# A change to a kernel

A Trainium2 kernel in raw Bass. Each change is traced through the code before it is run; then its result is given, and at the end why.

## The inputs

The reference program's inputs, by name, type and shape:

~~~text
x: float32 [8, 256, 128]
ctx_512: float32 [8, 64, 64]
g_xattn: float32 [1]
g_ffn: float32 [1]
L0_xattn_Wk: float32 [128, 128]
L0_xattn_bk: float32 [128]
L0_xattn_Wq: float32 [128, 128]
L0_xattn_bq: float32 [128]
L0_xattn_Wv: float32 [128, 128]
L0_xattn_bv: float32 [128]
L0_xattn_Wck: float32 [64, 128]
L0_xattn_bck: float32 [128]
L0_xattn_Wcq: float32 [128, 128]
L0_xattn_bcq: float32 [128]
L0_xattn_Wcv: float32 [64, 128]
L0_xattn_bcv: float32 [128]
L0_xattn_Wp: float32 [128, 128]
L0_xattn_bp: float32 [128]
L0_ffn_Wr: float32 [128, 8]
L0_ffn_br: float32 [8]
L0_ffn_ln_g: float32 [128]
L0_ffn_ln_b: float32 [128]
L0_ffn_W1: float32 [8, 128, 512]
L0_ffn_b1: float32 [8, 512]
L0_ffn_W2: float32 [8, 512, 128]
L0_ffn_b2: float32 [8, 128]
~~~

## The kernel

This version passes the check below. Parts that the changes do not touch are left out, as marked.

~~~python
from contextlib import ExitStack
import concourse.bass as bass
from concourse import mybir
ALU = mybir.AluOpType
ACT = mybir.ActivationFunctionType
AX_X = mybir.AxisListType.X
F32 = mybir.dt.float32
BF16 = mybir.dt.bfloat16
I32 = mybir.dt.int32
U32 = mybir.dt.uint32
P = 128
B = 8
T = 256
# ... lines 14 to 19 left out
E = 8
# ... lines 21 to 39 left out
NRT = 16
def build(nc, a, out):
    nchunk = 4
    CT = 4
    with ExitStack() as ctx:
# ... lines 45 to 53 left out
        def pb(i, n=1):
            return ps_all[:, 512 * i:512 * (i + n)]
# ... lines 56 to 73 left out
        before = sb("before", [P, P], BF16)
# ... lines 75 to 151 left out
        fill = sb("fill", [P, E])
        fill_i = sb("fill_i", [P, E], I32)
        pos = sb("pos", [P, 2, E])
# ... lines 155 to 167 left out
        at = [0]
# ... lines 169 to 178 left out
        s_stand_sp = sem("sp_wait_stands_alone")
# ... lines 180 to 208 left out
        s_pw = [sem(f"pieces_written_{c}") for c in range(4)]
# ... lines 210 to 214 left out
        s_ldq = sem("queries_loaded")
        s_ldk = sem("keys_loaded")
        s_ones = sem("ones_made")
        s_kone = [sem("shift_rows_of_first_keys_written"), sem("shift_rows_of_keys_written")]
        s_s = sem("scores_ready")
        s_red = sem("scores_reduced")
# ... lines 221 to 223 left out
        s_n2 = sem("shift2_done")
        s_mw = sem("shift_written")
        s_mr = sem("shift_rows_loaded")
        s_stt = sem("scoresT_ready")
# ... lines 228 to 235 left out
        s_yn = sem("heads_normalised")
        s_y = sem("y_summed")
        s_yt = sem("y_transposed")
        s_yts = sem("yT_copied")
        s_xb = sem("x_plus_bias")
        s_att = sem("attention_projected")
        s_x1 = sem("x1_done")
# ... lines 243 to 252 left out
        s_lg = sem("logits_done")
        s_xn = sem("expert_input_done")
        s_rt = sem("routing_step")
        s_ge = sem("gate_exp_done")
        s_rkp = sem("ranks_counted")
# ... lines 258 to 268 left out
        s_hTc = sem("hidden_activated")
        s_yp = sem("expert_output_projected")
        s_yc = sem("expert_output_biased")
# ... lines 272 to 282 stand in the diff
                   (rpack[:], a["rpack"].partition_broadcast(P)),
                   (ctx_sb[:], a["ctx"].rearrange("(t p) c -> p t c", p=P))]
        NLD = 3
# ... lines 286 to 291 left out
        def _(sp):
            for c in range(nchunk):
# ... lines 294 to 299 left out
            for ty in range(2):
                sp.dma_start(q_scr[:, ty, SHIFT:QROWS, :].rearrange("b r t -> r b t"),
                             zrows[0:R].unsqueeze(1).to_broadcast([R, B, NP * T])).then_inc(s_init, 16)
# ... lines 303 to 309 left out
            def write_pieces(c):
                for j in range(3):
                    sp.wait_ge(s_p3, 3 * c + j + 1)
                    for bb in range(2):
                        b = 2 * c + bb
                        dst = k_scr[b] if j == 1 else q_scr[b, j // 2, 0:SHIFT]
                        sp.dma_start(dst.rearrange("(i r) (n t) -> (r n) i t", i=3, n=NP),
                                     piece[c % 2][:, j, :, bb * T:(bb + 1) * T]).then_inc(s_pw[c], 16)
            def load(b):
                if not isinstance(b, int) or b >= 1:
                    sp.wait_ge(s_ldq, 16 * NLD * b)
                    sp.sem_inc(s_stand_sp, 1)
                    sp.wait_ge(s_ldk, 32 * NLD * b)
                    sp.sem_inc(s_stand_sp, 1)
                for run in KRUNS:
                    for h in range(2):
                        sp.dma_start(K[run[0] + h:run[0] + run[2]:2, bass.ds(b % RING, 1), h, :, :]
                                     .rearrange("r o n t -> r (o n t)"),
                                     k_scr[bass.ds(b, 1), run[1] + h:run[1] + run[2]:2].rearrange("o r t -> r (o t)")
                                     ).then_inc(s_ldk, 16)
                for run in QRUNS:
                    sp.dma_start(QQ[run[0]:run[0] + run[2], bass.ds(b % RING, 1)].rearrange("r o y n t -> r (o y) (n t)"),
                                 q_scr[bass.ds(b, 1), :, run[1]:run[1] + run[2], :]
                                 .rearrange("o y r t -> r (o y) t")).then_inc(s_ldq, 16)
            def shifts(hf, b, half):
                sp.wait_ge(s_n2, hf + 1)
                sp.sem_inc(s_stand_sp, 1)
                sp.dma_start(m_scr[bass.ds(hf, 1)].rearrange("o i r q -> r (o i) q"), shift[:]).then_inc(s_mw, 16)
                sp.wait_ge(s_mw, 16 * (hf + 1))
                sp.sem_inc(s_stand_sp, 1)
                sp.dma_start(QQ[SHIFT:SHIFT + 2 * NS, bass.ds(b % RING, 1), :, 4 * half:4 * half + 4, :]
                             .rearrange("i o y n t -> i (o y) (n t)"),
                             m_scr[bass.ds(hf, 1)].rearrange("o i (h y r) q -> (o i h) y (r q)", h=2, y=2)
                             ).then_inc(s_mr, 16)
                sp.wait_ge(s_mr, 16 * (hf + 1))
                sp.sem_inc(s_stand_sp, 1)
            def shift_rows(slots, done):
                for h in range(2):
                    sp.dma_start(K[SHIFT + h:SHIFT + 2 * NS:2, slots, h, :, :].rearrange("r s n t -> r s (n t)"),
                                 orows[0:NS].unsqueeze(1).to_broadcast([NS, slots.stop - slots.start, NP * T])
# ... lines 350 to 352 left out
            shift_rows(slice(0, 1), s_kone[0])
# ... lines 354 to 356 left out
            sp.wait_ge(s_pw[0], 16 * 6)
            load(0)
            load_context_keys()
            write_pieces(1)
            write_pieces(2)
# ... lines 362 to 389 stand in the diff
            sp.wait_ge(s_stt, 8 * B)
            sp.dma_start(kflat[:, 0:E * (F + C)], a["bpack"].partition_broadcast(P)).then_inc(s_eb, 16)
            dead_slots(sp, range(E // 2))
            def load_block(j, v):
                if not isinstance(j, int) or j >= U:
                    sp.wait_ge(s_yc, 2 * (j - U) + 2)
                    sp.sem_inc(s_stand_sp, 1)
# ... lines 397 to 405 left out
            with sp.Fori(1, NBLK // U) as i:
# ... lines 407 to 411 left out
        def _(pool):
# ... lines 413 to 419 left out
            pool.affine_select(out=ident[:], in_=ident[:], compare_op=ALU.not_equal, fill=1.0, base=0,
                               pattern=[[-1, P]], channel_multiplier=1).then_inc(s_cst, 1)
            pool.affine_select(out=causal[:], in_=causal[:], compare_op=ALU.is_ge, fill=NEG, base=0,
                               pattern=[[-1, P]], channel_multiplier=1).then_inc(s_cst, 1)
            pool.affine_select(out=before[:], in_=before[:], compare_op=ALU.is_gt, fill=0.0, base=0,
# ... lines 425 to 436 left out
            for c in range(nchunk):
                if c == 0:
                    pool.memset(flat[:, 0:NP * T // 2], 0.0).then_inc(s_zero, 1)
# ... lines 440 to 446 left out
                for j in range(3):
                    last = 0 if j == 1 else 2
                    pool.wait_ge(s_p2b, 3 * c + j + 1)
                    if j == 0 and c >= 2:
                        pool.wait_ge(s_pw[c - 2], 16 * 6)
# ... lines 452 to 475 left out
            def v_blocks(hf, b, half):
                if not isinstance(hf, int) or hf >= 2:
                    pool.wait_ge(s_pv, hf - 1)
                    pool.sem_inc(s_stand_pool, 1)
# ... lines 480 to 482 left out
            def select(b, k):
                pool.wait_ge(s_exp, 8 * b + k + 1)
                pool.sem_inc(s_stand_pool, 1)
# ... lines 486 to 488 left out
            def y_sum(hf, half):
                pool.wait_ge(s_yn, hf + 1)
                if half == 0 and (not isinstance(hf, int) or hf >= 2):
                    pool.wait_ge(s_yt, bass_half(hf))
                pool.tensor_tensor(y_sb[:, :, 64 * half:64 * half + 64], yn[:, 0], yn[:, 1], ALU.add).then_inc(s_y, 1)
            def bass_half(hf):
                return hf // 2
            def ffn_norm(b):
# ... lines 497 to 500 left out
                if not isinstance(b, int) or b >= 1:
# ... lines 502 to 506 left out
                pool.tensor_tensor(rs[:, 1, :], rs[:, 1, :], eps2[:], ALU.add).then_inc(s_zr, 1)
                pool.wait_ge(s_zr, n0 + 4)
                pool.tensor_tensor(rs[:, 1, :], rs[:, 1, :], half_neg[:, 0:2], ALU.pow).then_inc(s_zr, 1)
            def record(b):
                pool.wait_ge(s_xn, 2 * b + 2)
                pool.sem_inc(s_stand_pool, 1)
                pool.tensor_copy(rcd[:, buf(b), :, C:2 * C], x_sb[:, bass.ds(2 * b, 2), :]).then_inc(s_xc, 1)
            def scatter(b):
                pool.wait_ge(s_xc, b + 1)
                pool.sem_inc(s_stand_pool, 1)
                pool.wait_ge(s_rt, NRT * b + NRT)
                pool.sem_inc(s_stand_pool, 1)
                for t in range(2):
                    pool.indirect_dma_start(out=xs_scr, out_offset=bass.IndirectOffsetOnAxis(
                        ap=slot[:, buf(b), t:t + 1].bitcast(U32), axis=0), in_=rcd[:, buf(b), t, :], in_offset=None
                        ).then_inc(s_sc[buf(b)], 16)
            def body(b, prev3, prev2, prev, cur):
# ... lines 524 to 530 stand in the diff
                            v_blocks(2 * b, b, 0)
# ... lines 532 to 538 stand in the diff
                    if prev:
                        if k == 3:
                            y_sum(2 * b - 1, 1)
                        if k == 4:
                            if not isinstance(b, int) or b >= 2:
                                pool.wait_ge(s_x1, b - 1)
                            pool.sem_inc(s_stand_pool, 1)
                            pool.tensor_tensor(
                                xb[:], x_sb[:, bass.ds(2 * b - 2, 2), :],
                                att_bias[:].unsqueeze(1).to_broadcast([P, 2, C]), ALU.add).then_inc(s_xb, 1)
            pool.wait_ge(s_zero, 10)
            pool.wait_ge(s_v, nchunk)
            pool.wait_ge(s_vc, 2)
            body(0, False, False, False, True)
            pool.wait_ge(s_abias, 1)
            body(1, False, False, True, True)
            body(2, False, True, True, True)
            with pool.Fori(3, B) as b:
                body(b, True, True, True, True)
            body(B, True, True, True, False)
            body(B + 1, True, True, False, False)
            body(B + 2, True, False, False, False)
            def write_out(j, v):
                pool.wait_ge(s_yc, 2 * j + 2)
                pool.sem_inc(s_stand_pool, 1)
                pool.indirect_dma_start(out=out, out_offset=bass.IndirectOffsetOnAxis(
                    ap=yg[v][:, C:C + 1].bitcast(U32), axis=0), in_=yg[v][:, 0:C], in_offset=None,
                    bounds_check=B * T - 1, oob_is_err=False).then_inc(s_yw[v], 16)
            with pool.Fori(0, NBLK // U) as i:
# ... lines 568 to 574 left out
        def _(act):
# ... lines 576 to 588 left out
            for c in range(nchunk):
                if c >= 2:
                    act.wait_ge(s_pw[c - 2], 16 * 6)
                for j in range(3):
# ... lines 593 to 600 left out
                    if j == 1 and c < nchunk - 1:
# ... lines 602 to 608 left out
            def exp(b, k):
                act.wait_ge(s_stt, 8 * b + k + 1)
                if not isinstance(b, int) or b >= 1:
                    act.wait_ge(s_pv, 2 * b - 1 + k // 4)
                act.activation(probs[:, k, :], pb(2 + 2 * (k % 2), 2), ACT.Exp).then_inc(s_exp, 1)
            def vc_blocks(hf, b, half):
                if not isinstance(hf, int) or hf >= 2:
# ... lines 616 to 622 left out
            def shift1(hf):
                act.wait_ge(s_mt, hf + 1)
                if not isinstance(hf, int) or hf >= 1:
                    act.wait_ge(s_mw, 16 * hf)
                act.activation(shift[:, 0, :], pb(7)[0:32, 0:P], ACT.Copy, scale=-1.0).then_inc(s_n1, 1)
            def o_copy(hf):
                act.wait_ge(s_pv, hf + 1)
                if not isinstance(hf, int) or hf >= 1:
                    act.wait_ge(s_ot, hf)
                act.copy(o_sb[:], pb(6)).then_inc(s_osb, 1)
            def yT_copy(b):
                act.wait_ge(s_yt, b + 1)
                act.copy(yT[:], pb(7)[:, 0:T]).then_inc(s_yts, 1)
# ... lines 636 to 642 stand in the diff
                            vc_blocks(2 * b, b, 0)
# ... lines 644 to 661 stand in the diff
                        xn_norm(b - 2)
            def xn_norm(b):
                act.wait_ge(s_zr, 5 * b + 5)
                if isinstance(b, int) and b == B - 1:
                    act.wait_ge(s_sc[0], 32 * (b - 1))
                elif not isinstance(b, int) or 1 <= b < B - 2:
# ... lines 668 to 671 left out
            def gate_exp(b):
                act.wait_ge(s_rt, NRT * b + 2)
                act.activation(work[:], work[:], ACT.Exp).then_inc(s_ge, 1)
# ... lines 675 to 681 stand in the diff
            with act.Fori(3, 7) as b:
                body(b, True, True, True, True)
            body(7, True, True, True, False)
            body(8, True, True, False, False)
            body(9, True, False, False, False)
            dead_slots(act, range(E // 2, E))
            def block_T(j, v):
                act.wait_ge(s_gT, j + 1)
                if not isinstance(j, int) or j >= 2:
                    act.wait_ge(s_h, j - 1)
                act.activation(xnT[v], pb(6 + v)[:, 0:P], ACT.Identity, bias=ln_b, scale=ln_g).then_inc(s_gTc, 1)
            def hidden_T(j, v):
                act.wait_ge(s_hT, j + 1)
                if not isinstance(j, int) or j >= 2:
# ... lines 696 to 705 left out
            with act.Fori(1, NBLK // U) as i:
# ... lines 707 to 712 left out
        def _(dve):
            def stats(c):
# ... lines 715 to 724 left out
                dve.tensor_scalar(rstd[:, sl], mv[:, sl, 1], EPS, None, ALU.add).then_inc(s_st, 1)
# ... lines 726 to 734 left out
            def split(c, parts=range(3)):
                for j in parts:
                    at = 3 * c + j
                    first = 2 if j == 1 else 0
                    dve.wait_ge(s_full, at + 1)
                    if c:
                        dve.wait_ge(s_p3, at - 2)
                    dve.tensor_tensor(rest[:, j, :], full[:, j, :], piece[c % 2][:, j, first, :],
                                      ALU.subtract).then_inc(s_p2, 1)
                    dve.wait_ge(s_p2, at + 1)
                    if j == 0 and c >= 2:
                        dve.wait_ge(s_pw[c - 2], 16 * 6)
                    dve.tensor_copy(piece[c % 2][:, j, 1, :], rest[:, j, :]).then_inc(s_p2b, 1)
# ... lines 748 to 755 left out
            dve.tensor_tensor(bvs[:], bv_col[:, 0:1], bv_col[:, 1:2], ALU.add).then_inc(s_bvs, 1)
# ... lines 757 to 762 left out
            for c in range(nchunk):
# ... lines 764 to 778 left out
                if c == 1:
# ... lines 780 to 782 left out
                    dve.tensor_tensor(att_bias[:], pb(7)[:, 0:C], bp_bc, ALU.add).then_inc(s_abias, 1)
                if c == 2:
                    dve.wait_ge(s_kcl, 16 * 3)
                    for h in range(2):
                        dve.tensor_scalar(Kc[:, :, h, :], Kc0.rearrange("p (n t) -> p n t", t=TC),
                                          own_rows[:, h:h + 1], one_rows[:, h:h + 1], ALU.mult,
                                          ALU.add).then_inc(s_kcpad, 1)
            def reduce(hf, j):
                g = 4 * hf + j
                at = score_banks(hf, j)[0]
                for i in range(2):
                    dve.wait_ge(s_s, 2 * g + i + 1)
                    dve.tensor_reduce(top[:, j, 8 * i:8 * i + 8], pb(at[i]).rearrange("p (g k) -> p g k", k=64), AX_X,
                                      ALU.max).then_inc(s_red, 1)
            def maxima(hf):
                Mv = M[:, 0:32].rearrange("p (h y n u) -> p y h n u", y=2, h=2, n=4)
                dve.wait_ge(s_red, 8 * hf + 8)
                if not isinstance(hf, int) or hf >= 1:
                    dve.wait_ge(s_mt, hf)
                dve.tensor_reduce(Mv[:, 0, :, :, 1].rearrange("p h n -> p n h"),
                                  top[:, :, 0:8].rearrange("p n (h g) -> p n h g", h=2), AX_X, ALU.max).then_inc(s_m, 1)
                dve.tensor_reduce(Mv[:, 0, :, :, 0].rearrange("p h n -> p n h"),
                                  top[:, :, 8:12].rearrange("p n (h g) -> p n h g", h=2), AX_X, ALU.max).then_inc(s_m, 1)
                for u in range(2):
                    dve.tensor_copy(Mv[:, 1, :, :, u].rearrange("p h n -> p n h"),
                                    top[:, :, 12 + 2 * u:14 + 2 * u]).then_inc(s_m, 1)
                dve.wait_ge(s_m, 4 * hf + 4)
            def shift2(hf):
                dve.wait_ge(s_n1, hf + 1)
                dve.scalar_tensor_tensor(out=shift[:, 1, :], in0=pb(7)[0:32, 0:P], scalar=-1.0,
                                         in1=shift[:, 0, :], op0=ALU.mult, op1=ALU.subtract).then_inc(s_n2, 1)
            def normalise(hf):
                O = pb(7).rearrange("p (g r) -> p g r", r=16)
                dve.wait_ge(s_ot, hf + 1)
                dve.reciprocal(rec[:], O[:, :, 8]).then_inc(s_rec, 1)
                dve.wait_ge(s_rec, hf + 1)
                if not isinstance(hf, int) or hf >= 1:
                    dve.wait_ge(s_y, hf)
                dve.tensor_tensor(yn[:].rearrange("p y u (g d) -> p (y u g) d", d=D), O[:, :, 0:8],
                                  rec[:].unsqueeze(2).to_broadcast([P, 32, D]), ALU.mult).then_inc(s_yn, 1)
            def x1(b):
                dve.wait_ge(s_att, b + 1)
                dve.wait_ge(s_xb, b + 1)
                dve.tensor_tensor(x_sb[:, bass.ds(2 * b, 2), :], pb(7)[:, 0:2 * C]
                                  .rearrange("p (u c) -> p u c", u=2), xb[:], ALU.add).then_inc(s_x1, 1)
            def ffn_stats(b):
                at = 3 * b
                dve.wait_ge(s_x1, b + 1)
# ... lines 831 to 833 left out
                dve.wait_ge(s_zst, at + 1)
                dve.sem_inc(s_stand_dve, 1)
# ... lines 836 to 838 left out
                dve.wait_ge(s_zst, at + 2)
                dve.tensor_scalar(rs[:, 0, :], mvz[:, :, 1], EPS, None, ALU.add).then_inc(s_zst, 1)
            def z_norm(b):
                dve.wait_ge(s_zr, 5 * b + 1)
                if not isinstance(b, int) or b >= 1:
# ... lines 844 to 847 left out
            def logits(b):
                dve.wait_ge(s_lgp, b + 1)
                dve.tensor_tensor(logit[:],
                                  pb(7)[:, 0:2 * E].rearrange("p (t e) -> p t e", t=2),
                                  br_bc.unsqueeze(1).to_broadcast([P, 2, E]), ALU.add).then_inc(s_lg, 1)
            two = lambda v: v.unsqueeze(1).to_broadcast([P, 2, E])
            each = lambda v: v.unsqueeze(2).to_broadcast([P, 2, E])
            def choose(b, n):
                at = NRT * b
                if n == 1:
                    dve.wait_ge(s_lg, b + 1)
                    dve.tensor_reduce(top1[:], logit[:], AX_X, ALU.max).then_inc(s_rt, 1)
                if n == 2:
                    dve.wait_ge(s_rt, at + 1)
                    dve.tensor_tensor(work[:], logit[:], each(top1[:]), ALU.subtract).then_inc(s_rt, 1)
                if n == 3:
                    dve.wait_ge(s_rt, at + 1)
                    dve.tensor_tensor(ties[:], logit[:], each(top1[:]), ALU.is_equal).then_inc(s_rt, 1)
                if n == 4:
                    dve.wait_ge(s_rt, at + 3)
                    dve.tensor_tensor(ties[:], ties[:], two(desc[:]), ALU.mult).then_inc(s_rt, 1)
                if n == 5:
                    dve.wait_ge(s_rt, at + 4)
                    dve.tensor_reduce(last[:], ties[:], AX_X, ALU.max).then_inc(s_rt, 1)
                if n == 6:
                    dve.wait_ge(s_rt, at + 5)
                    dve.tensor_tensor(onehot[:], two(desc[:]), each(last[:]), ALU.is_equal).then_inc(s_rt, 1)
            def place(b, n):
                at = NRT * b
                if n == 7:
                    dve.wait_ge(s_ge, b + 1)
                    dve.tensor_reduce(gate[:], work[:], AX_X, ALU.add).then_inc(s_rt, 1)
                if n == 8:
                    dve.wait_ge(s_rt, at + 7)
                    dve.reciprocal(gate[:], gate[:]).then_inc(s_rt, 1)
                if n == 9:
                    dve.wait_ge(s_rt, at + 8)
                    if isinstance(b, int) and b != B - 2:
                        dve.wait_ge(s_xn, 2 * b + 2)
                    dve.tensor_scalar(rcd[:, buf(b), :, 2 * C], gate[:], tanh_g[:, 1:2], None, ALU.mult).then_inc(s_rt, 1)
                if n == 10:
                    dve.wait_ge(s_rkp, b + 1)
                    dve.tensor_tensor(pos[:], pb(7)[:, P:P + 2 * E].rearrange("p (t e) -> p t e", t=2), two(fill[:]),
                                      ALU.add).then_inc(s_rt, 1)
                if n == 11:
                    dve.wait_ge(s_rt, at + 10)
                    dve.tensor_tensor(fill[:], fill[:], pb(7)[:, P + 2 * E:P + 3 * E], ALU.add).then_inc(s_rt, 1)
                if n == 12:
                    dve.wait_ge(s_rt, at + 10)
                    dve.tensor_tensor(pos[:], pos[:], onehot[:], ALU.mult).then_inc(s_rt, 1)
                if n == 13:
                    dve.wait_ge(s_rt, at + 12)
                    dve.tensor_reduce(slot_f[:], pos[:], AX_X, ALU.add).then_inc(s_rt, 1)
                if n == 14:
                    dve.tensor_copy(rcd[:, buf(b), :, 2 * C + 1].bitcast(I32), tok[:]).then_inc(s_rt, 1)
                if n == 15:
                    dve.wait_ge(s_rt, at + 14)
                    dve.tensor_scalar(tok[:], tok[:], float(T), None, ALU.add).then_inc(s_rt, 1)
# ... lines 906 to 949 stand in the diff
            dve.tensor_copy(region[:], region_i[:]).then_inc(s_pre, 1)
            dve.tensor_copy(fill[:], region_i[:]).then_inc(s_pre, 1)
            dve.tensor_scalar(iota_p[:], iota[:], float(P), None, ALU.mult).then_inc(s_pre, 1)
            dve.wait_ge(s_pre, 5)
# ... lines 954 to 963 stand in the diff
            step = [NRT * B]
            def did(ins):
                step[0] += 1
                ins.then_inc(s_rt, 1)
                dve.wait_ge(s_rt, step[0])
            dve.tensor_copy(fill_i[:], fill[:]).then_inc(s_slot, 1)
            did(dve.tensor_tensor(count[:], fill[:], region[:], ALU.subtract))
            did(dve.tensor_tensor(over[:], count[:].unsqueeze(2).to_broadcast([P, E, NT]),
                                  iota_p[:, 0:NT].unsqueeze(1).to_broadcast([P, E, NT]), ALU.is_gt))
            did(dve.tensor_reduce(nblk[:], over[:], AX_X, ALU.add))
            a_, b_ = nblk, nb[0]
            for sh in (1, 2, 4):
                dve.tensor_copy(b_[:, 0:sh], a_[:, 0:sh]).then_inc(s_rt, 1)
                step[0] += 1
                did(dve.tensor_tensor(b_[:, sh:E], a_[:, sh:E], a_[:, 0:E - sh], ALU.add))
# ... lines 979 to 981 left out
            did(dve.tensor_reduce(own_f[:], passed[:], AX_X, ALU.add))
            did(dve.tensor_scalar(own_f[:], own_f[:], float(E - 1), None, ALU.min))
            did(dve.tensor_copy(owner[:], own_f[:]))
            did(dve.tensor_scalar(jump[:], nblk[:], -float(P), float(STRIDE), ALU.mult, ALU.add))
            did(dve.tensor_tensor(passed[:], passed[:], jump[:].unsqueeze(1).to_broadcast([P, NBLK, E]), ALU.mult))
            did(dve.tensor_reduce(row_f[:], passed[:], AX_X, ALU.add))
            did(dve.tensor_tensor(row_f[:], row_f[:], iota_p[:, 0:NBLK], ALU.add))
            did(dve.tensor_scalar(row_f[:], row_f[:], float(E * STRIDE), None, ALU.min))
            dve.tensor_copy(row_i[:], row_f[:]).then_inc(s_slot, 1)
            def bias1(j, n):
                e = dve.value_load(owner[0:1, bass.ds(j, 1)], min_val=0, max_val=E - 1)
                dve.wait_ge(s_h, j + 1)
                if not isinstance(j, int) or j >= 2:
                    dve.wait_ge(s_hT, j - 1)
                dve.tensor_tensor(hid[n % 2], pb(n % 2), b1_bc[:, bass.ds(e, 1), :].rearrange("p o f -> p (o f)"),
                                  ALU.add).then_inc(s_hc, 1)
            def bias2(j, v, turn):
                e = dve.value_load(owner[0:1, bass.ds(j, 1)], min_val=0, max_val=E - 1)
                dve.wait_ge(s_yp, j + 1)
                dve.tensor_tensor(yb[v % 2], pb(4 + v % 2)[:, 0:C], b2_bc[:, bass.ds(e, 1), :]
                                  .rearrange("p o f -> p (o f)"), ALU.add).then_inc(s_yb, 1)
# ... lines 1003 to 1006 left out
                dve.scalar_tensor_tensor(out=yg[v][:, 0:C], in0=yb[v % 2], scalar=rx[v][:, 2 * C:2 * C + 1],
                                         in1=rx[v][:, C:2 * C], op0=ALU.mult, op1=ALU.add).then_inc(s_yc, 1)
# ... lines 1009 to 1026 left out
        def _(pe):
# ... lines 1028 to 1069 left out
            def pass1(hf, b, half, j):
                hp = 4 * half + j
                at, before_it = score_banks(hf, j)
                slot = bass.ds(b % RING, 1)
                k2 = K[:, slot, :, hp].rearrange("p o h t -> p (o h) t")
                q2 = QQ[:, slot, 0, hp].rearrange("p o t -> p (o t)")
                qc2 = QQ[:, slot, 1, hp].rearrange("p o t -> p (o t)")
                kc2 = Kc[:, bass.ds(hp * B + b, 1)].rearrange("p o h t -> p (o h t)")
                mask = causal[:].unsqueeze(1).to_broadcast([P, 2, P])
                b0, b1 = pb(at[0]), pb(at[1])
                if before_it is not None:
                    pe.wait_ge(s_red, 2 * before_it + 1)
                pe.matmul(b0, q2[:, P:T], k2, start=True, stop=True)
                pe.matmul(b0.rearrange("p (h t) -> p h t", h=2)[:, :, P:T], ident_bf[:], mask, start=False, stop=True,
                          skip_group_check=True).then_inc(s_s, 1)
                if before_it is not None:
                    pe.wait_ge(s_red, 2 * before_it + 2)
                pe.matmul(b1[:, 0:256], q2[:, 0:P], k2[:, :, 0:P], start=True, stop=False)
                pe.matmul(b1[:, 0:256].rearrange("p (h t) -> p h t", h=2), ident_bf[:], mask, start=False, stop=True)
                pe.matmul(b1[:, 256:384], qc2[:, 0:P], kc2, start=True, stop=True)
                pe.matmul(b1[:, 384:512], qc2[:, P:T], kc2, start=True, stop=True).then_inc(s_s, 1)
            def pass2(b, k):
                g = 8 * b + k
# ... lines 1093 to 1099 stand in the diff
                k2 = K[:, slot, :, k].rearrange("p o h t -> p (o h) t")
                q2 = QQ[:, slot, 0, k].rearrange("p o t -> p (o t)")
                qc2 = QQ[:, slot, 1, k].rearrange("p o t -> p (o t)")
                b0, b1 = pb(2 + 2 * (k % 2)), pb(3 + 2 * (k % 2))
                for hh in range(2):
                    pe.matmul(b0[:, T * hh:T * hh + T], k2[:, hh, 0:P], q2, start=True, stop=True)
                    pe.matmul(b1[:, T * hh:T * hh + P], k2[:, hh, P:T], q2[:, P:T], start=True, stop=True)
                pe.matmul(b1.rearrange("p (g q) -> p g q", q=256)[:, :, P:256], Kc[:, bass.ds(k * B + b, 1)].rearrange("p o h t -> p (o h t)"),
                          qc2.rearrange("p (g q) -> p g q", q=P), start=True, stop=True).then_inc(s_stt, 1)
            def pv(hf, half):
# ... lines 1110 to 1112 left out
                if not isinstance(hf, int) or hf >= 1:
                    pe.wait_ge(s_osb, hf)
                O = pb(6)
                for step in range(5):
                    for q in range(4):
# ... lines 1118 to 1127 left out
                        if kb == 0:
                            pe.matmul(O[rows, 0:T], lhs, pr[:, T * hh:T * hh + T], start=(hh == 0),
                                      stop=(hh == 1))
                        else:
                            pe.matmul(O[rows, P:T], lhs, pr[:, 512 + T * hh:512 + T * hh + P], start=False,
                                      stop=False)
                ins.then_inc(s_pv, 1)
            def max_T(hf):
                pe.wait_ge(s_m, 4 * hf + 4)
                pe.transpose(pb(7)[:, 0:P], M[:], ident[:]).then_inc(s_mt, 1)
# ... lines 1138 to 1147 left out
            def project(b):
                pe.wait_ge(s_yts, b + 1)
# ... lines 1150 to 1152 left out
            def z_T(b):
                pe.wait_ge(s_z, 2 * b + 2)
                for i in range(2):
                    ins = pe.transpose(pb(7)[:, P * i:P * i + P], z[:, i, :], ident[:])
                ins.then_inc(s_zTp, 1)
            def route(b):
                pe.wait_ge(s_zT, b + 1)
                for i in range(2):
                    ins = pe.matmul(pb(7)[:, E * i:E * i + E], zT[:, P * i:P * i + P], w_r, start=True, stop=True)
                ins.then_inc(s_lgp, 1)
            def counts(b):
                pe.wait_ge(s_rt, NRT * b + 6)
                prefix, total = pb(7)[:, P:P + 2 * E], pb(7)[:, P + 2 * E:P + 3 * E]
                pe.matmul(prefix[:, 0:E], before[:], onehot[:, 0, :], start=True, stop=True)
                pe.matmul(prefix[:, E:2 * E], before[:], onehot[:, 1, :], start=True, stop=False)
# ... lines 1168 to 1231 stand in the diff
                    if prev and k == 7:
                        project(b - 1)
# ... lines 1234 to 1264 stand in the diff
                    pe.wait_ge(s_gTc, j - 1)
                pe.transpose(pb(6 + v % 2)[:, 0:P], rx[v][:, 0:C], ident[:]).then_inc(s_gT, 1)
            def expert(j):
                return pe.value_load(owner[0:1, bass.ds(j, 1)], min_val=0, max_val=E - 1)
            def hidden(j, n, e):
                pe.wait_ge(s_gTc, j + 1)
                if not isinstance(j, int) or j >= 2:
# ... lines 1272 to 1274 left out
            def hidden_T(j, v):
                pe.wait_ge(s_hc, j + 1)
                if not isinstance(j, int) or j >= 2:
# ... lines 1278 to 1281 left out
            def outp(j, v, e):
                pe.wait_ge(s_hTc, j + 1)
                if not isinstance(j, int) or j >= 2:
# ... lines 1285 to 1290 left out
            def step(j, n, turn, e):
# ... lines 1292 to 1295 left out
                if not isinstance(j, int) or j < NBLK - 1:
                    block_T(j + 1, (n + 1) % U, turn + (n + 1) // U)
                if not isinstance(j, int) or j >= 1:
# ... lines 1299 to 1350 left out
~~~

## The check

Each version is built for the chip and then run in the instruction-level simulator with its race detector on. The run must end, and the outputs must be finite and agree with the reference within bounds. A version can fail by a data race, a semaphore race, a deadlock, NaN or inf, wrong values, a read of memory that it has not written, or a refusal by the build. The simulator fills memory that was never written with NaN and refuses most reads of bytes that still belong to an earlier tile. The race detector takes semaphore waits and drains, with what follows from them, as order. Queue order serves between TensorE's matmuls and transposes, except in the row-tile case below; on another engine it does not order a compute instruction's write after an earlier compute instruction's read, whatever the distance. It also counts as data races, when nothing orders them, two engines on one PSUM bank and 32-partition quadrant, reads included; two matmuls from different row tiles of one tiling mode into one bank and quadrant; and two Pool instructions in which different Q7 cores both read or both write the same 16 partitions, the cores being counted from each operand's start partition. A wait on an engine's compute instruction covers its earlier compute instructions. Most reads of SBUF or PSUM bytes last written under another tensor's name are refused, padding included.

## Change 1, to the kernel above

~~~diff
--- before.py
+++ after.py
@@ -272,11 +272,11 @@
         s_yw = [sem(f"output_written_{i}") for i in range(U)]
         s_yb = sem("expert_output_biased_b")
         def score_banks(hf, j):
-            if isinstance(hf, int) and hf < 3:
+            if isinstance(hf, int) and hf < 2:
                 g = 4 * hf + j
                 if g < 4:
                     return ((6, 7), (0, 5))[g % 2], g - 2 if g >= 2 else None
-                return ((2, 3), (4, 5), (0, 1))[g % 3], 3 if g < 7 else g - 3
+                return ((0, 1), (2, 3), (4, 5), (0, 1))[g - 4], 3 if g < 7 else 4
             return (0, 1), 4 * hf + j - 1
         block = ctx.enter_context(nc.Block())
         weights = [(wpack[:], a["wpack"]), (cpack[:], a["cpack"]), (cols[:], a["cols"]),
@@ -362,28 +362,27 @@
             sp.wait_ge(s_zero, 14)
             shift_rows(slice(1, RING), s_kone[1])
             load(1)
-            for c in range(1, nchunk - 1):
-                sp.wait_ge(s_pw[c], 16 * 6)
-            load(2)
             shifts(0, 0, 0)
             write_pieces(3)
-            shifts(1, 0, 1)
-            sp.wait_ge(s_pw[3], 16 * 6)
             sp.wait_ge(s_io, 4)
             sp.dma_start(xs_scr[E * STRIDE:NSLOT], zrow[:]).then_inc(s_xsz, 16)
-            def body(b, ld, m0, m1):
+            def body(b, ld, m0):
+                shifts(2 * b + 1, b, 1)
                 if ld:
-                    sp.wait_ge(s_stt, 8 * b)
-                    sp.sem_inc(s_stand_sp, 1)
+                    if not isinstance(b, int) or b >= 1:
+                        sp.wait_ge(s_stt, 8 * b)
+                        sp.sem_inc(s_stand_sp, 1)
                     load(b + 2)
                 if m0:
                     shifts(2 * b + 2, b + 1, 0)
-                if m1:
-                    shifts(2 * b + 3, b + 1, 1)
-            body(0, False, True, True)
+            sp.wait_ge(s_pw[1], 16 * 6)
+            body(0, True, True)
+            for c in range(2, nchunk):
+                sp.wait_ge(s_pw[c], 16 * 6)
             with sp.Fori(1, 6) as b:
-                body(b, True, True, True)
-            body(6, False, True, True)
+                body(b, True, True)
+            body(6, False, True)
+            body(7, False, False)
             for dst, src in ((w1, a["w1"].rearrange("e p f -> p e f")),
                              (w2, a["w2"].rearrange("e (k p) c -> p e k c", p=P))):
                 sp.dma_start(dst, src).then_inc(s_ew, 16)
@@ -524,7 +523,7 @@
                 for k in range(NP):
                     if prev3 and k == 2:
                         record(b - 3)
-                    if prev3 and k == 4:
+                    if prev3 and k == 5:
                         scatter(b - 3)
                     if cur:
                         if k == 0:
@@ -532,7 +531,7 @@
                         if k == 4:
                             v_blocks(2 * b + 1, b, 1)
                         select(b, k)
-                    if prev and k == 0:
+                    if prev and k == 1:
                         y_sum(2 * b - 2, 0)
                     if prev2 and k == 1:
                         ffn_norm(b - 2)
@@ -636,7 +635,7 @@
             def zT_copy(b):
                 act.wait_ge(s_zTp, b + 1)
                 act.copy(zT[:], pb(7)[:, 0:T]).then_inc(s_zT, 1)
-            def body(b, prev2, prev, cur, m):
+            def body(b, prev2, prev, cur, p1):
                 for k in range(NP):
                     if cur:
                         if k == 2:
@@ -644,18 +643,18 @@
                         if k == 6:
                             vc_blocks(2 * b + 1, b, 1)
                         exp(b, k)
+                    if cur and k == 0:
+                        shift1(2 * b + 1)
                     if prev and k == 1:
                         o_copy(2 * b - 1)
-                    if m and k == 1:
-                        shift1(2 * b + 2)
                     if prev2 and k == 2:
                         zT_copy(b - 2)
+                    if p1 and k == 5:
+                        shift1(2 * b + 2)
+                    if cur and k == 5:
+                        o_copy(2 * b)
                     if prev2 and k == 6:
                         gate_exp(b - 2)
-                    if cur and k == 5:
-                        o_copy(2 * b)
-                    if m and k == 5:
-                        shift1(2 * b + 3)
                     if prev and k == 6:
                         yT_copy(b - 1)
                     if prev2 and k == 7:
@@ -675,7 +674,6 @@
             act.wait_ge(s_zero, 10)
             act.wait_ge(s_vc, 2)
             shift1(0)
-            shift1(1)
             body(0, False, False, True, True)
             body(1, False, True, True, True)
             body(2, True, True, True, True)
@@ -906,44 +904,44 @@
                 if n == 16:
                     dve.wait_ge(s_rt, at + 13)
                     dve.tensor_copy(slot[:, buf(b)], slot_f[:]).then_inc(s_rt, 1)
-            def body(b, prev3, prev2, prev, p1a, p1b):
+            def body(b, prev3, prev2, prev, cur, p1):
                 for k in range(NP):
                     if prev3:
-                        for n in ((7,), (8,), (12,), (13, 14), (15, 16))[k] if k < 5 else ():
+                        for n in ((7,), (8,), (), (12,), (13, 14), (15, 16))[k] if k < 6 else ():
                             place(b - 3, n)
-                    if (p1a and k < 4) or (p1b and k >= 4):
-                        reduce(2 * b + 3 + k // 4, k % 4)
-                    if prev and k == 0:
-                        normalise(2 * b - 2)
+                    if p1:
+                        reduce(2 * b + 2 + k // 4, k % 4)
                     if prev2 and k == 0:
                         ffn_stats(b - 2)
+                    if cur and k == 0:
+                        shift2(2 * b + 1)
                     if prev2 and k == 1:
                         z_norm(b - 2)
-                    if p1a and k == 1:
-                        shift2(2 * b + 2)
+                    if prev and k == 1:
+                        normalise(2 * b - 2)
                     if prev and k == 3:
                         normalise(2 * b - 1)
                     if prev2 and k == 4:
                         logits(b - 2)
-                    if p1a and k == 5:
-                        shift2(2 * b + 3)
+                    if p1 and k == 5:
+                        shift2(2 * b + 2)
                     if prev and k == 7:
                         x1(b - 1)
-                    if (p1a and k == 3) or (p1b and k == 7):
-                        maxima(2 * b + 3 + k // 4)
-                    if prev3 and k == 1:
+                    if p1 and k % 4 == 3:
+                        maxima(2 * b + 2 + k // 4)
+                    if prev3 and k == 2:
                         for n in (9, 10, 11):
                             place(b - 3, n)
                     if prev2:
                         for n in ((1,), (2, 3), (4,), (5, 6))[k - 4] if k >= 4 else ():
                             choose(b - 2, n)
-            for hf in range(3):
+            for hf in range(2):
                 for j in range(4):
                     reduce(hf, j)
                     if hf and j == 2:
                         shift2(hf - 1)
                 maxima(hf)
-                split(nchunk - 1, (hf,))
+                split(nchunk - 1, ((0,), (1, 2))[hf])
             dve.wait_ge(s_io, 6)
             dve.tensor_scalar(desc[:], iota[:, 0:E], -1.0, float(E), ALU.mult, ALU.add).then_inc(s_pre, 1)
             dve.tensor_copy(tok[:], tok_i[:]).then_inc(s_pre, 1)
@@ -954,10 +952,9 @@
             body(0, False, False, False, True, True)
             body(1, False, False, True, True, True)
             body(2, False, True, True, True, True)
-            with dve.Fori(3, 6) as b:
+            with dve.Fori(3, 7) as b:
                 body(b, True, True, True, True, True)
-            body(6, True, True, True, True, False)
-            body(7, True, True, True, False, False)
+            body(7, True, True, True, True, False)
             body(8, True, True, True, False, False)
             body(9, True, True, False, False, False)
             body(10, True, False, False, False, False)
@@ -1093,7 +1090,7 @@
                 if not isinstance(b, int) or g >= 2:
                     pe.wait_ge(s_exp, g - 1)
                 else:
-                    pe.wait_ge(s_red, 2 * (9 + g) + 2)
+                    pe.wait_ge(s_red, 2 * (5 + g) + 2)
                 if k % 4 == 0:
                     pe.wait_ge(s_mr, 16 * (2 * b + k // 4 + 1))
                 slot = bass.ds(b % RING, 1)
@@ -1168,64 +1165,65 @@
                 pe.matmul(prefix[:, E:2 * E], ones_bf[:], onehot[:, 0, :], start=False, stop=True)
                 pe.matmul(total, ones_bf[:], onehot[:, 0, :], start=True, stop=False)
                 pe.matmul(total, ones_bf[:], onehot[:, 1, :], start=False, stop=True).then_inc(s_rkp, 1)
-            def body(b, prev3, prev2, prev, cur, p1a, p1b):
+            def body(b, prev3, prev2, prev, cur, p1):
                 for k in range(NP):
                     if cur:
                         pass2(b, k)
-                    if p1a and k < 4:
-                        pass1(2 * b + 3, b + 1, 1, k)
-                    if p1b and k >= 4:
-                        if k == 4:
-                            pe.wait_ge(s_ldq, 16 * NLD * (b + 3))
-                            pe.wait_ge(s_ldk, 32 * NLD * (b + 3))
-                        pass1(2 * b + 4, b + 2, 0, k - 4)
-                    if prev and k == 0:
+                    if p1:
+                        if k == 0:
+                            pe.wait_ge(s_ldq, 16 * NLD * (b + 2))
+                            pe.wait_ge(s_ldk, 32 * NLD * (b + 2))
+                            if isinstance(b, int) and b == 0:
+                                pe.wait_ge(s_kone[1], 32)
+                        pass1(2 * b + 2 + k // 4, b + 1, k // 4, k % 4)
+                    if cur and k == 0:
                         if prev2:
                             pe.wait_ge(s_x1, b - 1)
+                        elif not prev:
+                            pe.wait_ge(s_n2, 1)
+                        else:
+                            pe.wait_ge(s_n2, 2 * b + 1)
+                        max_T(2 * b + 1)
+                    if prev and k == 1:
+                        if cur:
+                            pe.wait_ge(s_n2, 2 * b + 2)
+                        else:
+                            pe.wait_ge(s_x1, b - 1)
                         o_T(2 * b - 2)
-                    if prev and k == 1:
                         pv(2 * b - 1, 1)
-                    if prev and k == 1:
+                    if prev and k == 2:
                         pe.wait_ge(s_yn, 2 * b - 1)
-                    if prev3 and k == 1:
+                    if prev3 and k == 2:
                         if not prev2:
                             pe.wait_ge(s_lg, b - 2)
+                        elif not prev:
+                            pe.wait_ge(s_x1, b - 1)
                         counts(b - 3)
-                    if p1a and k == 1:
-                        max_T(2 * b + 2)
-                    if prev3 and k == 2:
+                    if prev2 and k == 2:
+                        z_T(b - 2)
+                    if prev3 and k == 3:
                         pe.wait_ge(s_rt, NRT * (b - 3) + 11)
-                    if prev2 and k == 2:
-                        if p1a:
-                            pe.wait_ge(s_n2, 2 * b + 3)
-                        elif prev:
-                            pe.wait_ge(s_yn, 2 * b - 1)
-                        else:
-                            pe.wait_ge(s_x1, b - 1)
-                        z_T(b - 2)
                     if prev and k == 3:
                         if prev2:
                             pe.wait_ge(s_zT, b - 1)
-                        elif p1a:
-                            pe.wait_ge(s_n2, 2 * b + 3)
                         o_T(2 * b - 1)
                     if prev2 and k == 4:
                         if prev:
                             pe.wait_ge(s_yn, 2 * b)
                         route(b - 2)
-                    if cur and k == 5:
-                        pv(2 * b, 0)
-                    if p1a and k == 5:
+                    if p1 and k == 5:
                         if prev2:
                             pe.wait_ge(s_lg, b - 1)
                         elif prev:
                             pe.wait_ge(s_yn, 2 * b)
                         else:
-                            pe.wait_ge(s_n2, 3)
-                        max_T(2 * b + 3)
+                            pe.wait_ge(s_n2, 2)
+                        max_T(2 * b + 2)
+                    if cur and k == 5:
+                        pv(2 * b, 0)
                     if prev and k == 6:
-                        if p1a:
-                            pe.wait_ge(s_n2, 2 * b + 4)
+                        if p1:
+                            pe.wait_ge(s_n2, 2 * b + 3)
                         else:
                             pe.wait_ge(s_lg, b - 1)
                         y_T(b - 1)
@@ -1234,31 +1232,26 @@
             pe.wait_ge(s_abias, 1)
             pe.wait_ge(s_vc, 2)
             pe.wait_ge(s_kcpad, 2)
-            for hf in range(3):
-                if hf % 2 == 0:
-                    pe.wait_ge(s_ldq, 16 * NLD * (hf // 2 + 1))
-                    pe.wait_ge(s_ldk, 32 * NLD * (hf // 2 + 1))
-                    pe.wait_ge(s_kone[hf // 2], 32)
+            pe.wait_ge(s_ldq, 16 * NLD)
+            pe.wait_ge(s_ldk, 32 * NLD)
+            pe.wait_ge(s_kone[0], 32)
+            for hf in range(2):
                 if hf == 1:
                     pe.wait_ge(s_full, 3 * nchunk)
                     pe.wait_ge(s_v, nchunk)
                 for j in range(4):
-                    pass1(hf, hf // 2, hf % 2, j)
+                    pass1(hf, 0, hf, j)
                     if hf and j == 1:
-                        if hf == 2:
-                            pe.wait_ge(s_n2, 1)
-                        max_T(hf - 1)
-            pe.wait_ge(s_n2, 2)
-            body(0, False, False, False, True, True, True)
-            body(1, False, False, True, True, True, True)
-            body(2, False, True, True, True, True, True)
-            with pe.Fori(3, 6) as b:
-                body(b, True, True, True, True, True, True)
-            body(6, True, True, True, True, True, False)
-            body(7, True, True, True, True, False, False)
-            body(8, True, True, True, False, False, False)
-            body(9, True, True, False, False, False, False)
-            body(10, True, False, False, False, False, False)
+                        max_T(0)
+            body(0, False, False, False, True, True)
+            body(1, False, False, True, True, True)
+            body(2, False, True, True, True, True)
+            with pe.Fori(3, 7) as b:
+                body(b, True, True, True, True, True)
+            body(7, True, True, True, True, False)
+            body(8, True, True, True, False, False)
+            body(9, True, True, False, False, False)
+            body(10, True, False, False, False, False)
             def block_T(j, v, turn):
                 pe.wait_ge(s_rx[v], 16 * (turn + 1))
                 if not isinstance(j, int) or j >= 2:
~~~

### Trace

1. The hunks in order.
 - `score_banks`: the special plan shrinks to hf<2; g=4..7 use banks (0,1),(2,3),(4,5),(0,1).
 - SP: the loads and shift DMAs are reordered; `body(b, ld, m0)` starts with `shifts(2b+1)`; the `s_pw` waits move.
 - Pool: `scatter` moves from k=4 to k=5, and `y_sum(2b-2,0)` from k=0 to k=1.
 - ACT: `shift1(2b+1)` goes to k=0 and `shift1(2b+2)` to k=5; the early `shift1(1)` is dropped.
 - DVE: first passes are two halves ahead instead of three; `normalise(2b-2)` moves to k=1 after `z_norm`; places 9-11 go to k=2, 12 to k=3, 13-14 to k=4, 15-16 to k=5; the prologue has two halves.
 - PE: `pass2`'s first waits use `5 + g`; most users of bank 7 are rearranged or get other waits.

2. Do the new prologue banks collide? g=4 takes (0,1) after `s_red` 7 and 8, so g=3 on (0,5) has been read. g=6 takes (4,5) and waits 7 and 8, and bank 5 is read by then. g=7 takes (0,1) with before_it 4, waiting 9 and 10. g=8 takes (0,1) with before_it 7, waiting 15 and 16. `pass2(0,0)` on (2,3) waits 2*5+2=12, which is g=5 read. `pass2(0,1)` on (4,5) waits 14, which is g=6 read. Closed by these numbers. The setup users of banks 1 to 4 are still covered by the retained `s_full`/`s_v` waits at hf=1.

3. Can SP starve PE? `shifts(0)` needs `s_n2`≥1, from `shift2(0)` after g=6 is reduced, and PE reaches g=6 without SP's later work. `write_pieces(3)` needs `split(3,(1,2))` after `maxima(1)`, also before any PE body. `shifts(1)` needs `shift2(1)` in DVE `body(0)` k=0. That needs `pass1(2,…,0)` and hence load(1), issued earlier on SP. load(2) reads chunk 1 after `s_pw[1]`≥96; load(3) comes after `s_pw[2]` and `s_pw[3]`. In a middle trip, PE body(4) wants `s_ldq`≥288, which is load(5), issued by SP body(3). Last: body(5) loads 7 and body(6) loads none. No cycle here.

4. Does `max_T(2b+1)` at k=0 get its answer? `maxima(2b+1)` ran at k=7 of the previous DVE body. ACT does `exp(b,0)` then `shift1(2b+1)`; DVE does reduce, then `shift2(2b+1)`. PE then waits `s_n2`≥2b+2 at k=1 before `o_T(2b-2)`. For b=1 these are 3 before `max_T(3)` and 4 before `o_T(0)`. `shift` is protected by ACT's `s_mw`≥16*hf. Closed.

5. Does Pool's k=1 agree with DVE's k=1? First body with both prev and prev2 is b=2. Pool issues, in order:
 - `select(2, 1)`;
 - `if prev and k == 1: y_sum(2 * b - 2, 0)`, that is `y_sum(2,0)`, which opens with `pool.wait_ge(s_yn, hf + 1)`: `s_yn`≥3;
 - `if prev2 and k == 1: ffn_norm(b - 2)`, that is `ffn_norm(0)`.

 DVE at b=2, k=1 issues `reduce(6,1)`, then `z_norm(0)`, then `normalise(2)`. `z_norm(0)` opens with `dve.wait_ge(s_zr, 5 * b + 1)`: `s_zr`≥1. The third `s_yn` increment comes from `normalise(2)`, behind that wait; `normalise(0)` and `normalise(1)` in body(1) give only 2.

6. Who raises `s_zr` to 1? The printed increments of `s_zr` are in Pool's `ffn_norm`: the `eps2` add, then `pool.wait_ge(s_zr, n0 + 4)`, then the `pow`, giving five per b with `xn_norm` waiting 5b+5. The first ones are in left-out lines of that region. The data fit: DVE's `ffn_stats` writes variance plus EPS into `rs[:, 0, :]`, and the printed `pow` step for `rs[:, 1, :]` is Pool's. Thus `z_norm(0)` waits for Pool's `ffn_norm(0)`, which stands behind `y_sum(2,0)` on Pool, which waits for `normalise(2)`, which stands behind `z_norm(0)` on DVE. In the old order, `normalise(2b-2)` and `y_sum(2b-2,0)` were both at k=0, ahead of both norms, so no loop existed. Now the loop is closed. The Trainium skill gives these engines in-order queues, so neither later instruction can slip past.

7. Can an earlier value release it? `s_zr` starts at 0 and no `ffn_norm` runs in Pool body(0) or body(1), where prev2 is False. `s_yn` stands at 2. Nothing printed releases either side. The remaining uncertainty is the left-out place of the first `s_zr` increment.

8. If that loop were absent, is bank 7 safe at k=2? For b=3 PE does `counts(0)`, writing columns 128 to 151, then directly `z_T(1)`, whose second transpose writes columns 128 to 255. The wait `s_rt`≥NRT*(b-3)+11 now comes at k=3, after `z_T`. `z_T`'s own `s_z` wait concerns `z_norm(1)`, called by DVE at k=1, before places 10 and 11 read the counts at k=2. So PE's write is unordered with DVE's reads of the same bank: a data race in body(3).

9. Does `s_rt` still count in order? At k=4 DVE does places 13 and 14, then `choose(b-2,1)`; places 15 and 16 follow at k=5. The increments are at+14, at+15 (choose), at+16 (place 15) and at+17 (place 16, the write of `slot`). `scatter(b-3)` waits `NRT * b + NRT`, which is at+16, so it can read `slot` before place 16 writes it. A second race, again only from b=3.

10. Are the other k=3 to k=7 users of bank 7 ordered? `o_T(2b-1)` follows `s_zT`≥b-1; `route` follows `s_yn`≥2b; `max_T(2b+2)` follows `s_lg`≥b-1; `y_T` follows `s_n2`≥2b+3. These close.

11. Ranking: the Pool/DVE wait loop is met in body(2), on every schedule, so body(3) with its two races is never reached. The forecast is a deadlock, with a data race as the alternative if the hidden `s_zr` producer is not where the printed code points.

Verdict before the run: it deadlocks (chance of passing: 2 in 100).

### Result

The version deadlocked.

~~~text
DeadlockException: Deadlock detected!
simulate(): machine quiescent with 9 timeline(s) still parked — deadlock:
  Core 0: DVE waits for PL, PL waits for DVE.
  The program has branches, so an instruction said to be still to come may never run.
  Core 0: DVE is stuck at I-2207 (TensorScalarPtr, kernel.py:844): ffn_rstd_step (Sem176) is 0 and must be >= 1. PL I-924 (TensorTensor, kernel.py:498) would add 1, but comes 2 instructions after I-921, where PL is stuck; 19 more instructions would add to it.
  Core 0: PL is stuck at I-921 (EventSemaphore, just before kernel.py:492): heads_normalised (Sem164) is 2 and must be >= 3. DVE I-2213 (TensorTensor, kernel.py:819) would add 1, but comes 4 instructions after I-2207, where DVE is stuck; 7 more instructions would add to it.
  Core 0: PE is stuck at I-4087 (EventSemaphore, just before kernel.py:1153): heads_normalised (Sem164) is 2 and must be >= 3. DVE I-2213 (TensorTensor, kernel.py:819) would add 1, but comes 4 instructions after I-2207, where DVE is stuck; 7 more instructions would add to it.
  Core 0: SP is stuck at I-312 (EventSemaphore, just before kernel.py:337): shift2_done (Sem152) is 6 and must be >= 7. DVE I-2247 (TensorScalarPtr, kernel.py:810) would add 1, but comes 24 instructions after I-2207, where DVE is stuck; 3 more instructions would add to i
~~~

## Trying a fix

Steps 5 and 6 found this loop: `ffn_rstd_step` 0 of 1 parks DVE in `z_norm`; `heads_normalised` 2 of 3 parks Pool in `y_sum` and PE. Putting `normalise(2 * b - 2)` first restores both engines' old order. Steps 8 and 9's slips are mended as well.

~~~diff
--- before.py
+++ after.py
@@ -908,5 +908,5 @@
                 for k in range(NP):
                     if prev3:
-                        for n in ((7,), (8,), (), (12,), (13, 14), (15, 16))[k] if k < 6 else ():
+                        for n in ((7,), (8,), (), (12,), (13, 14, 15, 16))[k] if k < 5 else ():
                             place(b - 3, n)
                     if p1:
@@ -916,8 +916,8 @@
                     if cur and k == 0:
                         shift2(2 * b + 1)
+                    if prev and k == 1:
+                        normalise(2 * b - 2)
                     if prev2 and k == 1:
                         z_norm(b - 2)
-                    if prev and k == 1:
-                        normalise(2 * b - 2)
                     if prev and k == 3:
                         normalise(2 * b - 1)
@@ -1200,8 +1200,8 @@
                             pe.wait_ge(s_x1, b - 1)
                         counts(b - 3)
+                    if prev3 and k == 2:
+                        pe.wait_ge(s_rt, NRT * (b - 3) + 11)
                     if prev2 and k == 2:
                         z_T(b - 2)
-                    if prev3 and k == 3:
-                        pe.wait_ge(s_rt, NRT * (b - 3) + 11)
                     if prev and k == 3:
                         if prev2:
~~~

`normalise(2)` needs only `o_T(2)` and an earlier `y_sum`, so Pool passes on to `ffn_norm(0)`. `z_T` now follows places 10 and 11; that wait is safe because DVE needs only `counts` and earlier PE work for it. All 16 routing increments again precede the next `choose`, so `scatter` waits for the write of `slot`. The risk is a write-after-read order in left-out lines that rested on the old schedule; a pass is likely. Chance of passing: 86 in 100.

The patched version passed the check.

The run confirms that the patched version ends, without a reported race; it was not run on a chip. It cures the loop. "restores both engines' old order" is false for Pool: `y_sum` already stood ahead of `ffn_norm`, and only DVE's pair had turned. The `+11` wait and place 15-16 hunks were not tested alone, so neither is proven. Given up: the later slot of places 15 and 16, and `z_T` ahead of places 10 and 11.

## Why change 1 failed

The rule, from the code and the message: on two engines that issue in order, each waited for an increment queued behind the other's wait. Before the change `normalise` and `y_sum` both stood at k=0, ahead of `z_norm` and `ffn_norm`. The Trainium skill's TensorE page gives DVE a strict FIFO queue and GPSIMD one per Q7 core, so a chip would hang too (not run).

The trace in hindsight. The trace's forecast was right, and step 5 decided it.

Step 6 rested on left-out lines for the first `s_zr` increment; the message settles that doubt by naming I-924 on Pool, two instructions after I-921.

The second faults of steps 8 and 9 recount correctly. `counts(0)` writes columns 128 to 151 and `z_T(1)` writes 128 to 255 before the `+11` wait; place 16 is increment at+17 while `scatter` waits for at+16. Both lie in body(3), which the failing run did not reach, so no run has shown either. The patched version has neither.

To carry over. When calls are moved between slots of a software pipeline on in-order engines, list, for each kind of trip, beginning with the first in which the moved calls run beside the other calls of that slot (here body(2), where `prev3` is still off), what each engine issues, and check that no wait stands ahead of the increment which the other engine needs before it can answer.
